# A change to a kernel

A Trainium2 kernel in raw Bass. Each change is traced through the code before it is run; then its result is given, and at the end why.

## The inputs

From the reference program:

~~~python
kernel_name = 'mk_xattn_ffn_d2_seqx_r2_c4c0eb'
~~~

The reference program's inputs, by name, type and shape:

~~~text
x: float32 [8, 512, 512]
ctx_768: float32 [8, 77, 384]
mask_1x1xSxS2_bk0: bool [1, 1, 512, 77]
mask_BxS2_bf1: bool [8, 77]
L0_xattn_ln_gamma: float32 [512]
L0_xattn_ln_beta: float32 [512]
L0_xattn_Wq: float32 [512, 1024]
L0_xattn_Wkv: float32 [384, 2048]
L0_xattn_Wo: float32 [1024, 512]
L0_xattn_bo: float32 [512]
L0_ffn_fast_b: float32 [16, 16]
L0_ffn_w_fc: float32 [2048, 512]
L0_ffn_w_proj: float32 [512, 2048]
L0_ffn_u: float32 [2048, 16]
L0_ffn_v: float32 [16, 512]
L0_ffn_gate: float32 []
L1_xattn_Wq: float32 [512, 512]
L1_xattn_Wk: float32 [384, 512]
L1_xattn_Wv: float32 [384, 512]
L1_xattn_Wo: float32 [512, 512]
L1_ffn_w1: float32 [2048, 512]
L1_ffn_conv_w: float32 [2048, 1, 3]
L1_ffn_conv_b: float32 [2048]
L1_ffn_w2: float32 [512, 2048]
~~~

## The kernel

This version passes the check below. Parts that the changes do not touch are left out, as marked.

~~~python
from contextlib import ExitStack
import concourse.bass as bass
from concourse import mybir
ALU = mybir.AluOpType
ACT = mybir.ActivationFunctionType
AX_X = mybir.AxisListType.X
F32 = mybir.dt.float32
F16 = mybir.dt.float16
BF16 = mybir.dt.bfloat16
U8 = mybir.dt.uint8
RMAX = bass.bass_isa.ReduceOp.max
RADD = bass.bass_isa.ReduceOp.add
P = 128
NSEQ, SEQ, DM = 8, 512, 512
NT = SEQ // P
KC = DM // P
NKEY, DCTX = 77, 384
CC = DCTX // P
NH = 16
HID = 2048
# ... lines 21 to 23 left out
TINY = 1e-30
MASKED = -1e30
ROUND = 12582912.0
# ... lines 27 to 29 left out
START = 1
ENGINES = ("sync", "gpsimd", "scalar", "vector", "tensor")
class Plan:
    def __init__(self, counter, name, lead, body, last, after=None):
# ... lines 34 to 37 left out
        self.base = after.total if after else {g: 0 for g in groups}
# ... lines 39 to 43 left out
    def before(self, part, b, product):
        names = [n for n, _ in self.lists[part]]
        at = names.index(product)
# ... lines 47 to 59 left out
class Space:
    def __init__(self, tensor, nbytes):
        self.tensor, self.nbytes, self.at = tensor, nbytes, 0
    def cut(self, shape, dtype, parts=P):
        n = 1
        for s in shape:
            n *= s
        width = 4 if dtype == F32 else (1 if dtype == U8 else 2)
        size = (n * width + 31) // 32 * 32
        v = self.tensor[0:parts, self.at // 2:(self.at + (n * width + 1) // 2 * 2) // 2]
        self.at += size
        assert self.at <= self.nbytes, (self.at, self.nbytes)
        if dtype != F16:
            v = v.bitcast(dtype)
        names = [chr(ord("a") + i) for i in range(len(shape))]
        if len(shape) > 1:
            v = v.rearrange(f"p ({' '.join(names)}) -> p {' '.join(names)}", **dict(zip(names[1:], shape[1:])))
        return v
def program(nc, d, out):
    ctx = ExitStack()
    with ctx:
        def sem(name):
            return ctx.enter_context(nc.semaphore(name))
        counters = []
        def counter(name):
            counters.append(sem(name))
            return counters[-1]
        W_BYTES, WORK_BYTES, TAIL0 = 57344, 95744, 3712
        x_sb = ctx.enter_context(nc.sbuf_tensor("x_sb", [P, NSEQ * NT, DM], F32))
        w_mem = ctx.enter_context(nc.sbuf_tensor("w_mem", [P, W_BYTES // 2], F16))
        work_mem = ctx.enter_context(nc.sbuf_tensor("work_mem", [P, WORK_BYTES // 2], F16))
        ctxT = ctx.enter_context(nc.sbuf_tensor("ctxT", [P, 2, CC, NSEQ * NKEY], F16))
        id16 = ctx.enter_context(nc.sbuf_tensor("id16", [P, P], F16))
        id32 = ctx.enter_context(nc.sbuf_tensor("id32", [P, P], F32))
# ... lines 94 to 96 left out
        consts = ctx.enter_context(nc.sbuf_tensor("consts", [P, 96], F32))
        cwb = ctx.enter_context(nc.sbuf_tensor("cwb", [P, 4 * MH], F32))
        psum = ctx.enter_context(nc.psum_tensor("psum", [P, 8, 512], F32))
        id_zero, id_done = sem("id_zero"), sem("id_done")
        amax_ctx = consts[:, 0:1]
        parts = {e: [] for e in ENGINES}
        def work():
            return Space(work_mem, WORK_BYTES)
        def weights():
            return Space(w_mem, W_BYTES)
        def bank16(i, n=1):
# ... lines 108 to 123 stand in the diff
                pool.memset(zero4[:], 0.0)
                pool.memset(epsilon[:], EPS)
                for m in (id16, id32):
                    pool.memset(m[:], 0.0).then_inc(id_zero, 1)
                pool.wait_ge(id_zero, 2)
# ... lines 129 to 197 stand in the diff
            def scalar(act):
                act.wait_ge(recs, 1)
                for i, (raw, w, _, _) in enumerate(mats):
                    act.activation(flat(w[:, 0]), flat(raw), ACT.Copy, scale=rec[:, i:i + 1]).then_inc(hi, 1)
            def vector(dve):
                steps = [0]
                def step(ins):
# ... lines 205 to 240 stand in the diff
                step(dve.tensor_tensor(sc_out, sc_out, top[:, i_o:i_o + 1], ALU.mult))
                dve.wait_ge(recs, 1)
                step(dve.tensor_scalar(qbias, qbias, rec[:, 0:1], None, ALU.mult))
                for i, (raw, w, _, _) in enumerate(mats):
                    dve.wait_ge(hi, i + 1)
# ... lines 246 to 252 stand in the diff
            with eng.Fori(0, NSEQ - 1) as b:
                body("body", b)
            body("last", NSEQ - 1)
# ... lines 256 to 260 left out
        norm_sems = [counter(f"norm_{n}") for n in ("stats", "meanvar", "rstd_step", "rstd", "xn")]
        norm_counts = {"sequences": 0, "steps": 0, "rstds": 0, "offsets": 0}
        class Norm:
            def __init__(self, space, double, tiles=NT, on_act=False):
# ... lines 265 to 282 left out
                self.stats_done, self.mv_done, self.rstd_steps, self.rstd_done, self.xn_done = norm_sems
            def statistics(self, dve, b):
                c = b + self.seqs
                for t in range(NT):
                    dve.bn_stats(self.stats[:, t, :], x_sb[:, b * NT + t, :]).then_inc(self.stats_done, 1)
                dve.wait_ge(self.stats_done, START + c * NT + NT)
                dve.memset(self.holder, 0.0)
                for t in range(NT):
                    dve.bn_aggr(self.mv[:, t, :], self.stats[:, t, :]).then_inc(self.mv_done, 1)
            def rstds(self, pool, b):
                c, n = b + self.seqs, 0
                rstds = self.rstds0 + b * self.per_rstds
                def step(ins):
                    nonlocal n
                    n += 1
                    ins.then_inc(self.rstd_steps, 1)
                    pool.wait_ge(self.rstd_steps, START + self.steps0 + b * self.per_steps + n)
                pool.wait_ge(self.mv_done, START + c * NT + NT)
                var = self.mv[:, :, 1]
                step(pool.tensor_tensor(self.t1, var, epsilon[:], ALU.add))
                if not self.double:
                    pool.tensor_tensor(self.rstd, self.t1, neghalf[:], ALU.pow).then_inc(self.rstd_done, 1)
                    if self.on_act:
                        self.offsets(pool, b)
                    return
                step(pool.tensor_tensor(self.t2, self.t1, neghalf[:], ALU.pow))
                step(pool.tensor_tensor(self.t1, self.t2, self.t2, ALU.mult))
                step(pool.tensor_tensor(self.t1, self.t1, var, ALU.mult))
                step(pool.tensor_tensor(self.t1, self.t1, epsilon[:], ALU.add))
                pool.tensor_tensor(self.t1, self.t1, neghalf[:], ALU.pow).then_inc(self.rstd_done, 1)
                pool.wait_ge(self.rstd_done, START + rstds + 1)
                pool.tensor_tensor(self.rstd, self.t1, self.t2, ALU.mult).then_inc(self.rstd_done, 1)
                if self.on_act:
                    self.offsets(pool, b)
# ... lines 317 to 323 left out
            def normalise(self, eng, b, t):
                if self.on_act:
                    eng.wait_ge(offset_steps, 2 * (b + self.seqs0) + 2)
                    eng.activation(self.xn[:, t % self.tiles, :], x_sb[:, b * NT + t, :], ACT.Identity,
                                   bias=self.offset[:, t:t + 1], scale=self.rstd[:, t:t + 1]).then_inc(self.xn_done, 1)
                    return
                self.wait_rstd(eng, b)
                eng.tensor_scalar(self.xn[:, t % self.tiles, :], x_sb[:, b * NT + t, :], self.mv[:, t, 0:1],
                                  self.rstd[:, t:t + 1], ALU.subtract, ALU.mult).then_inc(self.xn_done, 1)
# ... lines 333 to 337 left out
        offset_steps = sem("norm_offsets")
# ... lines 339 to 341 left out
        att_sems = {n: sem(f"att_{n}") for n in ATT}
# ... lines 343 to 347 left out
        def attention(L, D, w, mask):
            INNER = NH * D
            OC = INNER // P
            HPG = P // D
            GPB = 4 // HPG
            NU = 2 * NT
            OW = D if L == 0 else D + 1
            CPU = OC // 2
            s = work()
# ... lines 357 to 362 stand in the diff
            eT = s.cut([2, 2, 8, P], F16)
            mx, rinv, esum = (s.cut([2, 8], F32) for _ in range(3))
            o = s.cut([2, 4, P], F32)
            oT = s.cut([2, 2, OC, P], F16)
# ... lines 367 to 373 stand in the diff
            NK, NV = OC // 4, INNER // 512
            if L == 0:
                before_t = {0: ["wo"], 1: ["x2"], 2: ["wo"], 3: ["q1"], 4: ["wo"], 5: ["q3"], 6: ["wo"], 7: ["q6"]}
                after_t = {0: ["o", "x0"], 1: ["o", "x3"], 2: ["o"], 3: ["o", "q2"], 4: ["o"], 5: ["o", "q4"],
                           6: ["o", "q5"], 7: ["o", "q7"]}
                after_pv = {0: ["x1"], 1: ["q0"], 2: ["v0"], 4: ["k0"], 6: ["k1"], 7: ["v1"]}
            else:
                before_t = {0: ["wo"], 1: ["x2"], 2: ["wo"], 3: ["q0"], 4: ["wo"], 5: ["q1"], 6: ["wo"], 7: ["q3"]}
# ... lines 382 to 388 stand in the diff
                    if 0 <= at - back < NSEQ * NU:
                        made.append((kind, (at - back) // NU, (at - back) % NU))
                def fillers(names):
# ... lines 392 to 423 left out
            def tensor(pe):
# ... lines 425 to 465 left out
                def scores(b, u):
                    g0 = U0 + b * NU + u
# ... lines 468 to 480 left out
                def turn_e(b, u):
                    g0 = U0 + b * NU + u
# ... lines 483 to 488 left out
                def values(b, u):
                    g0 = U0 + b * NU + u
# ... lines 491 to 493 left out
                    pe.wait_ge(t_free, g0 + 1)
# ... lines 495 to 516 left out
                            n += 1
                    last.then_inc(f_full, 1)
                for it in turns:
# ... lines 520 to 525 stand in the diff
                                turn_e(b, i)
                            elif kind == "PV":
# ... lines 528 to 540 left out
            def scalar(act):
                def item_hi(p):
                    kind, b, i = p
                    act.wait_ge(f_full, item[p] + 1)
                    got = psum[:, bank(p), :]
# ... lines 546 to 560 left out
                    else:
                        t, j0 = (i // 2, 4 * (i % 2)) if L == 0 else (i, 0)
                        last = act.activation(oT[:, t % 2, 0, j0:j0 + 4, :], got.rearrange("p (j n) -> p j n", j=4),
                                              ACT.Copy)
                    last.then_inc(f_hi, 1)
                    if kind == "x" and i < NT - 2:
# ... lines 567 to 572 stand in the diff
                    g0 = U0 + b * NU + u
# ... lines 574 to 587 stand in the diff
                                for q_ in made:
                                    if q_[0] == "S":
                                        exponentials(q_[1], q_[2])
                        if n == 7 and it + 2 < NSEQ:
# ... lines 592 to 601 stand in the diff
                    m = mask[:, u // 2, :] if L == 0 else mask[:, b, :]
                    dve.wait_ge(s_full, g0 + 1)
                    dve.tensor_tensor(e[:, i].rearrange("p (a h) k -> p a h k", a=2),
                                      psum[:, 0:2, 0:4 * NKEY].rearrange("p a (h k) -> p a h k", h=4),
                                      m.unsqueeze(1).unsqueeze(1).to_broadcast([P, 2, 4, NKEY]),
                                      ALU.add).then_inc(s_free, 1)
                    dve.wait_ge(s_free, g0 + 1)
                    dve.tensor_reduce(mx[:, i], e[:, i], AX_X, ALU.max).then_inc(smax, 1)
                def sum_of_e(b, u):
                    g0 = U0 + b * NU + u
                    dve.wait_ge(sexp, g0 + 1)
                    dve.tensor_reduce(esum[:, g0 % 2], e[:, g0 % 2], AX_X, ALU.add).then_inc(summed, 1)
                    dve.wait_ge(summed, g0 + 1)
                    dve.reciprocal(rinv[:, g0 % 2], esum[:, g0 % 2]).then_inc(rec, 1)
                def turned_lo(b, u):
                    g0 = U0 + b * NU + u
                    dve.wait_ge(t_hi, g0 + 1)
                    dve.tensor_tensor(eT[0:NKEY, g0 % 2, 1].rearrange("p h n -> p (h n)"),
                                      psum[0:NKEY, 2:4, :].rearrange("p a n -> p (a n)"),
                                      eT[0:NKEY, g0 % 2, 0].rearrange("p h n -> p (h n)"),
                                      ALU.subtract).then_inc(t_free, 1)
                def divide(b, u):
                    g0 = U0 + b * NU + u
                    ov = psum[:, 4, 0:8 * OW].rearrange("p (a h x) -> p a h x", a=2, x=OW)
                    rv = rinv[:, g0 % 2].rearrange("p (a h) -> p a h", a=2)
                    dve.wait_ge(pv_full, g0 + 1)
                    if L == 1:
                        dve.reciprocal(rv, ov[:, :, :, D]).then_inc(rec, 1)
                    dve.wait_ge(rec, g0 + 1)
# ... lines 631 to 636 left out
                def item_lo(p):
                    kind, b, i = p
                    dve.wait_ge(f_hi, split[p] + 1)
                    got = psum[:, bank(p), :]
# ... lines 641 to 644 left out
                        last = dve.scalar_tensor_tensor(out=q[:, b % 2, 1, i, :], in0=got, scalar=w["qbias"][:, i:i + 1],
                                                        in1=q[:, b % 2, 0, i, :], op0=ALU.add, op1=ALU.subtract)
# ... lines 647 to 662 left out
                def add_to_x(p, b, t):
                    dve.wait_ge(f_full, item[p] + 1)
                    if L == 0:
                        dve.wait_ge(bo_added, BO0 + b * NT + t + 1)
                    xt = x_sb[:, b * NT + t, :]
# ... lines 668 to 676 stand in the diff
                            if p[0] == "S":
                                less_maximum(p[1], p[2])
# ... lines 679 to 683 left out
                                divide(p[1], p[2])
                            elif p[0] == "wo":
# ... lines 686 to 699 stand in the diff
                        pool.wait_ge(smax, g0 + 1)
                        pool.tensor_tensor(e[:, g0 % 2], e[:, g0 % 2],
                                           mx[:, g0 % 2].unsqueeze(2).to_broadcast([P, 8, NKEY]),
                                           ALU.subtract).then_inc(less, 1)
                        if L == 0 and n < NT:
                            xt = x_sb[:, it * NT + n, :]
# ... lines 706 to 714 stand in the diff
        tail = work()
        tail.at = WORK_BYTES - TAIL0
# ... lines 717 to 742 stand in the diff
            projT = sp_w.cut([MH, DM], F16)
            u_st = sp_w.cut([HID], BF16)
            v_rep = sp_w.cut([2, KC, P], F16)
            out_scale = sp_w.cut([DM], F32)
# ... lines 747 to 762 left out
            sums, scale, rscale = (small.cut([MH + KC], F32) for _ in range(3))
# ... lines 764 to 767 left out
            pj_scaled, pj_rounded = sem("prep_ffn0_proj_scaled"), sem("prep_ffn0_proj_rounded")
            u_fb_read, u_read, u_ready = (sem(f"prep_ffn0_{n}") for n in ("u_fb_read", "u_read", "u_ready"))
# ... lines 770 to 782 left out
            def sync(sp):
                for dst, src in ((uT[0:RANK], d["uT"]), (fb[0:RANK], d["fb"]),
                                 (vT, d["vT"].rearrange("(k p) n -> p k n", p=P)),
                                 (gate, d["gate"].to_broadcast([P, 1])), (sel, d["sel"])):
                    sp.dma_start(dst, src).then_inc(got, 16)
                sp.dma_start(raw_pj, d["w_proj"].rearrange("(m p) n -> p m n", p=P)).then_inc(got_pj, 16)
            def scalar(act):
# ... lines 790 to 802 left out
                for m in range(KC):
                    act.activation(raw_pj[:, m, :], raw_pj[:, m, :], ACT.Identity, bias=roundc,
                                   scale=rscale[:, MH + m:MH + m + 1]).then_inc(pj_rounded, 1)
# ... lines 806 to 859 left out
            def vector(dve):
                n = [0]
                def step(ins):
                    n[0] += 1
                    ins.then_inc(steps, 1)
                    dve.wait_ge(steps, n[0])
                step(dve.memset(roundc, ROUND))
                dve.wait_ge(got, 16 * 5)
                step(dve.tensor_reduce(rav, vT.rearrange("p k r -> p (k r)"), AX_X, ALU.max,
                                       apply_absolute_value=True))
                dve.tensor_copy(fb_rep[0:RANK], fb[0:RANK].unsqueeze(1).to_broadcast([RANK, 8, RANK])).then_inc(v_top, 1)
                dve.wait_ge(got_fc, 16)
                dve.tensor_reduce(sums[:, ACT_SUMS:MH], raw_fc[:, ACT_SUMS:MH, :], AX_X, ALU.add,
                                  apply_absolute_value=True)
# ... lines 874 to 1060 left out
                        dve.tensor_tensor(tmp[:, t, :], psum[:, 6 + t % 2, :], w["out_scale"], ALU.mult)\
# ... lines 1062 to 1086 left out
            def sync(sp):
                sp.dma_start(m8, d["mask1"].to_broadcast([P, NSEQ * NKEY])).then_inc(mask_in, 16)
            def vector(dve):
                dve.wait_ge(mask_in, 16)
                flat = mask.rearrange("p b k -> p (b k)")
                dve.tensor_copy(flat, m8).then_inc(steps, 1)
                dve.wait_ge(steps, 1)
                dve.tensor_scalar(flat, flat, 1.0, -MASKED, ALU.subtract, ALU.mult).then_inc(steps, 1)
                dve.wait_ge(steps, 2)
# ... lines 1096 to 1126 left out
            def sync(sp):
                for i in (6, 7):
                    sp.dma_start(place(i), source(i)).then_inc(got, 16)
# ... lines 1130 to 1151 left out
                def step(ins):
                    n[0] += 1
                    ins.then_inc(steps, 1)
                    dve.wait_ge(steps, n[0])
# ... lines 1156 to 1180 left out
        def ffn1(w):
# ... lines 1182 to 1192 left out
            YC, LB, FB = 6, 2, 4
# ... lines 1194 to 1234 left out
                def step(ins):
                    n[0] += 1
                    ins.then_inc(scales, 1)
                    dve.wait_ge(scales, START + seq * 3 + n[0])
# ... lines 1239 to 1383 left out
                    def step(ins):
                        n[0] += 1
                        ins.then_inc(hscale, 1)
                        dve.wait_ge(hscale, START + (b - 1) * 4 + n[0])
# ... lines 1388 to 1483 left out
            def gpsimd(pool):
                def lo(seq, t):
# ... lines 1486 to 1517 left out
            def sync(sp):
                for b in range(NSEQ):
                    sp.wait_ge(out_free, START + (b + 1) * NT)
                    sp.dma_start(out[b].rearrange("(t p) n -> p t n", p=P),
                                 x_sb[:, b * NT:(b + 1) * NT, :]).then_inc(stored, 16)
                sp.wait_ge(stored, 16 * NSEQ)
            for en, f in zip(ENGINES, (sync, gpsimd, scalar, vector, tensor)):
                parts[en].append(f)
        stored = sem("stored")
        meets = [0]
        met = sem("met")
        def meet():
            meets[0] += 1
            n = len(ENGINES) * meets[0]
            for e in ENGINES:
                def one(eng, n=n):
                    eng.drain().then_inc(met, 1)
# ... lines 1535 to 1546 stand in the diff
        meet()
# ... lines 1548 to 1554 stand in the diff
        beside_att1 = len(parts["sync"])
        attention(1, 32, w2, mask1)
# ... lines 1557 to 1564 left out
        def _(sp):
# ... lines 1566 to 1568 left out
        def _(pool):
# ... lines 1570 to 1572 left out
        def _(act):
# ... lines 1574 to 1576 left out
        def _(dve):
# ... lines 1578 to 1580 left out
        def _(pe):
# ... lines 1582 to 1615 left out
~~~

## The check

Each version is built for the chip and then run in the instruction-level simulator with its race detector on. The run must end, and the outputs must be finite and agree with the reference within bounds. A version can fail by a data race, a semaphore race, a deadlock, NaN or inf, wrong values, a read of memory that it has not written, or a refusal by the build. The simulator fills memory that was never written with NaN and refuses most reads of bytes that still belong to an earlier tile.

## Change 1, to the kernel above

~~~diff
--- before.py
+++ after.py
@@ -108,16 +108,16 @@
             return psum[:, i:i + n, :].rearrange("p b n -> p (b n)").bitcast(F16)\
                 .rearrange("p (j n) -> p j n", n=P)
         x_first, x_in = sem("x_first"), sem("x_in")
-        def load_x():
-            def sync(sp):
-                for b in range(NSEQ):
-                    sp.dma_start(x_sb[:, b * NT:(b + 1) * NT, :],
-                                 d["x"][b].rearrange("(t p) n -> p t n", p=P)).then_inc(x_in if b else x_first, 16)
-            parts["sync"].append(sync)
+        x_second, mask_in, mask_steps = sem("x_second"), sem("mask_in"), sem("mask_steps")
+        cleared0, scales_done = sem("att0_cleared"), sem("att0_score_scales")
+        att0_q1, att0_kbd, att0_v = [0], [None], [None]
+        def load_x(sp, b, done):
+            sp.dma_start(x_sb[:, b * NT:(b + 1) * NT, :],
+                         d["x"][b].rearrange("(t p) n -> p t n", p=P)).then_inc(done, 16)
+        def start_counters(sp):
+            for c in counters:
+                sp.sem_inc(c, START)
         def phase_start():
-            def sync(sp):
-                for c in counters:
-                    sp.sem_inc(c, START)
             def gpsimd(pool):
                 pool.memset(ones[:], 1.0)
                 pool.memset(neghalf[:], -0.5)
@@ -129,69 +129,246 @@
                 for m in (id16, id32):
                     pool.affine_select(out=m[:], in_=m[:], compare_op=ALU.not_equal, fill=1.0, base=0,
                                        pattern=[[-1, P]], channel_multiplier=1).then_inc(id_done, 1)
-            parts["sync"].append(sync)
             parts["gpsimd"].append(gpsimd)
         ahead = {}
         FFN0_END, FFN0_WEIGHTS_END = WORK_BYTES - 4 * KC * DM, 2 * (2 * KC * HID + HID + 2 * KC * P + 2 * DM)
-        def prepare_attention(L, D, first):
+        def prepare_att0():
+            L, D = 0, 64
+            INNER = NH * D
+            OC = INNER // P
+            sp_w = weights()
+            wq = sp_w.cut([2, KC, INNER], F16)
+            wkv = sp_w.cut([2, CC, 2 * INNER], F16)
+            wo = sp_w.cut([2, OC, DM], F16)
+            xr = Space(x_sb[:].rearrange("p t n -> p (t n)").bitcast(F16), NSEQ * NT * DM * 4)
+            xr.at = 2 * NT * DM * 4
+            raw_c = xr.cut([CC, NSEQ * NKEY], F32)
+            gam, bet, gs, rowmax = (xr.cut([KC], F32) for _ in range(4))
+            am, top = xr.cut([8], F32), xr.cut([8], F32)
+            xr.at = 3 * NT * DM * 4
+            raw_k, raw_v = xr.cut([CC, INNER], F32), xr.cut([CC, INNER], F32)
+            xr.at = 6 * NT * DM * 4
+            raw_q = xr.cut([KC, INNER], F32)
+            sp_o = work()
+            sp_o.at = att0_q1[0]
+            raw_o = sp_o.cut([OC, DM], F32)
+            rec, tops_k = consts[:, 8:13], consts[:, 13:18]
+            qbias = consts[:, 23:31]
+            sc_exp, sc_out = consts[:, 31:32], consts[:, 32:33]
+            got_q, got_c, got_k, got_v, got_o, tops, all_tops, recs, hi, lo, o_steps, o_lo, bias_mm, steps = (
+                sem(f"prep_att0_{n}") for n in (
+                    "wq_loaded", "ctx_loaded", "wk_loaded", "wv_loaded", "wo_loaded", "maxima", "all_maxima",
+                    "reciprocals", "hi", "lo", "wo_hi", "wo_lo", "bias_mm", "steps"))
+            LO_Q, LO_C, LO_K, LO_V = KC, KC + 1, KC + 2, KC + 3
+            HI_O = KC + 4
+            wk = wkv[:, :, :, 0:INNER]
+            wv = wkv[:, :, :, INNER:2 * INNER]
+            n_steps = [0]
+            def sync(sp):
+                sp.dma_start(raw_q, d["L0_wq"].rearrange("(k p) n -> p k n", p=P)).then_inc(got_q, 16)
+                sp.dma_start(gam, d["gamma"]).then_inc(got_q, 16)
+                sp.dma_start(bet, d["beta"]).then_inc(got_q, 16)
+                load_x(sp, 0, x_first)
+                sp.dma_start(raw_c, d["ctxT"].rearrange("(k p) n -> p k n", p=P)).then_inc(got_c, 16)
+                for raw, got, c in ((raw_k, got_k, 0), (raw_v, got_v, INNER)):
+                    sp.dma_start(raw, d["L0_wkv"][:, c:c + INNER].rearrange("(k p) n -> p k n", p=P)).then_inc(got, 16)
+                sp.dma_start(m8, d["mask0"].rearrange("(t p) k -> p t k", p=P)).then_inc(mask_in, 16)
+                load_x(sp, 1, x_second)
+                sp.dma_start(raw_o, d["L0_wo"].rearrange("(k p) n -> p k n", p=P)).then_inc(got_o, 16)
+                sp.dma_start(bo_b, d["bo"].rearrange("(a n) -> a n", a=1).to_broadcast([P, DM])).then_inc(bo_in, 16)
+            def load_rest(sp):
+                sp.wait_ge(bias_mm, 1)
+                sp.wait_ge(lo, LO_V)
+                for b in (6, 7, 3, 4, 5):
+                    load_x(sp, b, x_in)
+                sp.wait_ge(recs, 4)
+                sp.wait_ge(steps, done_steps[0])
+                load_x(sp, 2, x_in)
+            def tensor(pe):
+                pe.wait_ge(got_q, 48)
+                for j in range(INNER // P):
+                    for k in range(KC):
+                        last = pe.matmul(psum[:, 0, j:j + 1], raw_q[:, k, j * P:(j + 1) * P], bet[:, k:k + 1],
+                                         start=(k == 0), stop=(k == KC - 1))
+                last.then_inc(bias_mm, 1)
+            def clear(pool):
+                for i in range(2):
+                    pool.memset(att0_kbd[0][:, i].rearrange("p a j h k -> p (a j h k)"), 0.0).then_inc(cleared0, 1)
+                    pool.memset(att0_v[0][:, i].rearrange("p a h x -> p (a h x)"), 0.0).then_inc(cleared0, 1)
+            def all_maxima(pool, i, a, n):
+                pool.wait_ge(tops, i)
+                pool.partition_all_reduce(top[:, a:a + n], am[:, a:a + n], P, RMAX).then_inc(all_tops, 1)
+            def lo_of_wo(pool):
+                pool.wait_ge(hi, HI_O)
+                pool.tensor_tensor(wo[:, 1], raw_o, wo[:, 0], ALU.subtract).then_inc(o_lo, 1)
+            def step(dve, ins):
+                n_steps[0] += 1
+                ins.then_inc(steps, 1)
+                dve.wait_ge(steps, n_steps[0])
+            def maxima_of_q(dve):
+                dve.wait_ge(got_q, 48)
+                step(dve, dve.tensor_reduce(rowmax, raw_q, AX_X, ALU.max, apply_absolute_value=True))
+                dve.tensor_reduce(am[:, 1:2], rowmax, AX_X, ALU.max)
+                dve.tensor_reduce(am[:, 2:3], bet, AX_X, ALU.max, apply_absolute_value=True)
+                step(dve, dve.tensor_tensor(rowmax, rowmax, gam, ALU.mult))
+                dve.tensor_reduce(am[:, 0:1], rowmax, AX_X, ALU.max, apply_absolute_value=True).then_inc(tops, 1)
+            def reciprocal_of_q(dve):
+                dve.wait_ge(all_tops, 1)
+                step(dve, dve.scalar_tensor_tensor(out=top[:, 1:2], in0=top[:, 1:2], scalar=0.5, in1=top[:, 2:3],
+                                                   op0=ALU.mult, op1=ALU.mult))
+                step(dve, dve.tensor_tensor(top[:, 0:1], top[:, 0:1], top[:, 1:2], ALU.max))
+                step(dve, dve.tensor_scalar(tops_k[:, 0:1], top[:, 0:1], TINY, None, ALU.max))
+                step(dve, dve.reciprocal(rec[:, 0:1], tops_k[:, 0:1]))
+                dve.tensor_scalar(gs, gam, rec[:, 0:1], None, ALU.mult).then_inc(recs, 1)
+                dve.wait_ge(bias_mm, 1)
+                step(dve, dve.tensor_scalar(qbias, psum[:, 0, 0:INNER // P], rec[:, 0:1], None, ALU.mult))
+            def hi_of_q(act):
+                act.wait_ge(recs, 1)
+                for k in range(KC):
+                    act.activation(wq[:, 0, k, :], raw_q[:, k, :], ACT.Copy, scale=gs[:, k:k + 1]).then_inc(hi, 1)
+            def lo_of_q(dve):
+                dve.wait_ge(recs, 1)
+                for k in range(KC):
+                    dve.wait_ge(hi, k + 1)
+                    dve.scalar_tensor_tensor(out=wq[:, 1, k, :], in0=raw_q[:, k, :], scalar=gs[:, k:k + 1],
+                                             in1=wq[:, 0, k, :], op0=ALU.mult, op1=ALU.subtract).then_inc(lo, 1)
+            def maximum_of(dve, raw, got, i):
+                dve.wait_ge(got, 16)
+                return dve.tensor_reduce(am[:, i:i + 1], raw.rearrange("p c n -> p (c n)"), AX_X, ALU.max,
+                                         apply_absolute_value=True)
+            def reciprocals(dve, i, a, n):
+                dve.wait_ge(all_tops, i)
+                step(dve, dve.tensor_scalar(tops_k[:, a - 2:a - 2 + n], top[:, a:a + n], TINY, None, ALU.max))
+                dve.reciprocal(rec[:, a - 2:a - 2 + n], tops_k[:, a - 2:a - 2 + n]).then_inc(recs, 1)
+            def hi_of(act, raw, w, i, r):
+                act.wait_ge(recs, r)
+                act.activation(w[:, 0], raw, ACT.Copy, scale=rec[:, i - 2:i - 1]).then_inc(hi, 1)
+            def lo_of(dve, raw, w, i, r, n):
+                dve.wait_ge(recs, r)
+                dve.wait_ge(hi, n)
+                dve.scalar_tensor_tensor(out=w[:, 1], in0=raw, scalar=rec[:, i - 2:i - 1], in1=w[:, 0],
+                                         op0=ALU.mult, op1=ALU.subtract).then_inc(lo, 1)
+            def scaled_wo(act):
+                act.wait_ge(recs, 4)
+                act.activation(wo[:, 0], raw_o, ACT.Copy, scale=rec[:, 4:5]).then_inc(o_steps, 1)
+                act.wait_ge(o_steps, 1)
+                act.activation(raw_o, raw_o, ACT.Copy, scale=rec[:, 4:5]).then_inc(hi, 1)
+            def score_scales(dve):
+                dve.wait_ge(recs, 2)
+                dve.tensor_copy(amax_ctx, tops_k[:, 1:2])
+                step(dve, dve.tensor_tensor(sc_exp, tops_k[:, 2:3], tops_k[:, 1:2], ALU.mult))
+                dve.scalar_tensor_tensor(out=sc_exp, in0=tops_k[:, 0:1], scalar=float(D) ** -0.5, in1=sc_exp,
+                                         op0=ALU.mult, op1=ALU.mult).then_inc(scales_done, 1)
+            def out_scale(dve):
+                step(dve, dve.tensor_tensor(sc_out, tops_k[:, 3:4], tops_k[:, 1:2], ALU.mult))
+                step(dve, dve.tensor_tensor(sc_out, sc_out, tops_k[:, 4:5], ALU.mult))
+                done_steps[0] = n_steps[0]
+                rows_of_mask(dve, sc_out)
+            def vector_after(p, dve):
+                if p == ("x", 0, NT - 1):
+                    maximum_of(dve, raw_c, got_c, 3)
+                elif p == ("q", 0, 0):
+                    maximum_of(dve, raw_k, got_k, 4).then_inc(tops, 1)
+                elif p == ("q", 0, 1):
+                    maximum_of(dve, raw_v, got_v, 5).then_inc(tops, 1)
+                elif p == ("q", 0, 2):
+                    reciprocals(dve, 2, 3, 2)
+                    score_scales(dve)
+                elif p == ("q", 0, 3):
+                    lo_of(dve, raw_c, ctxT[:], 3, 2, LO_C)
+                elif p == ("q", 0, 4):
+                    lo_of(dve, raw_k, wk, 4, 2, LO_K)
+                elif p == ("q", 0, 5):
+                    reciprocals(dve, 3, 5, 1)
+                elif p == ("q", 0, 6):
+                    lo_of(dve, raw_v, wv, 5, 3, LO_V)
+                elif p == ("q", 0, 7):
+                    mask_rows(dve)
+                elif p == ("k", 0, 1):
+                    maximum_of(dve, raw_o, got_o, 6).then_inc(tops, 1)
+                elif p == ("v", 0, 0):
+                    reciprocals(dve, 4, 6, 1)
+                elif p == ("v", 0, 1):
+                    out_scale(dve)
+            def scalar_after(p, act):
+                if p == ("q", 0, 2):
+                    hi_of(act, raw_c, ctxT[:], 3, 2)
+                elif p == ("q", 0, 3):
+                    hi_of(act, raw_k, wk, 4, 2)
+                elif p == ("q", 0, 5):
+                    hi_of(act, raw_v, wv, 5, 3)
+                elif p == ("v", 0, 1):
+                    scaled_wo(act)
+            def tensor_before(p, pe):
+                if p == ("q", 0, 0):
+                    pe.wait_ge(lo, LO_Q)
+                elif p == ("k", 0, 0):
+                    pe.wait_ge(lo, LO_K)
+                elif p == ("v", 0, 0):
+                    pe.wait_ge(lo, LO_V)
+                elif p == ("wo", 0, 0):
+                    pe.wait_ge(o_lo, 1)
+            def scalar_before(p, act):
+                if p == ("q", 0, 0):
+                    act.wait_ge(steps, qbias_step[0])
+                elif p in (("k", 0, 0), ("v", 0, 0)):
+                    act.wait_ge(cleared0, 4)
+                elif p == ("q", 1, 0):
+                    act.wait_ge(o_lo, 1)
+            def vector_start(dve, statistics):
+                maxima_of_q(dve)
+                statistics()
+                reciprocal_of_q(dve)
+                qbias_step[0] = n_steps[0]
+                lo_of_q(dve)
+            def gpsimd_start(pool, rstds):
+                clear(pool)
+                all_maxima(pool, 1, 0, 3)
+                rstds(0)
+                all_maxima(pool, 2, 3, 2)
+                all_maxima(pool, 3, 5, 1)
+                rstds(1)
+                all_maxima(pool, 4, 6, 1)
+                lo_of_wo(pool)
+            done_steps, qbias_step = [29], [11]
+            parts["sync"].append(sync)
+            parts["tensor"].append(tensor)
+            return dict(wq=wq, wkv=wkv, wo=wo, qbias=qbias, sc_exp=sc_exp, sc_out=sc_out, vector_after=vector_after,
+                        scalar_after=scalar_after, tensor_before=tensor_before, scalar_before=scalar_before,
+                        vector_start=vector_start, gpsimd_start=gpsimd_start, hi_of_q=hi_of_q, load_rest=load_rest)
+        def prepare_attention(L, D):
             INNER = NH * D
             OC = INNER // P
             sp_w, sp_r = weights(), work()
             wq = sp_w.cut([2, KC, INNER], F16)
             wkv = sp_w.cut([2, CC, 2 * INNER], F16)
             wo = sp_w.cut([2, OC, DM], F16)
-            if first:
-                raw_q = sp_r.cut([KC, INNER], F32)
-                raw_kv = sp_r.cut([CC, 2 * INNER], F32)
-            else:
-                pre, pre_w = work(), weights()
-                pre.at, pre_w.at = FFN0_END, FFN0_WEIGHTS_END
-                raw_q = pre.cut([KC, INNER], F32)
-                raw_kv = pre_w.cut([CC, 2 * INNER], F32)
+            pre, pre_w = work(), weights()
+            pre.at, pre_w.at = FFN0_END, FFN0_WEIGHTS_END
+            raw_q = pre.cut([KC, INNER], F32)
+            raw_kv = pre_w.cut([CC, 2 * INNER], F32)
             raw_o = sp_r.cut([OC, DM], F32)
-            raw_c = sp_r.cut([CC, NSEQ * NKEY], F32) if first else None
-            gam, bet = sp_r.cut([KC], F32), sp_r.cut([KC], F32)
-            base = 8 if first else 40
+            base = 40
             am, top, rec = (consts[:, base + 5 * i:base + 5 * i + 5] for i in range(3))
             qbias = consts[:, base + 15:base + 23]
             sc_exp, sc_out = consts[:, base + 23:base + 24], consts[:, base + 24:base + 25]
             name = f"prep_att{L}"
-            got_q, got_kv, got_c, got_o, scaled, tops, all_tops, recs, hi, bias_mm, consts_done = (
+            got_q, got_kv, got_o, tops, all_tops, recs, hi, consts_done = (
                 sem(f"{name}_{n}") for n in
-                ("wq_loaded", "wkv_loaded", "ctx_loaded", "wo_loaded", "gamma", "maxima", "all_maxima", "reciprocals",
-                 "hi", "bias_mm", "consts"))
-            mats = [(raw_q, wq, got_q, 48 if first else 16), (raw_kv, wkv, got_kv, 16 if first else 32)] + \
-                ([(raw_c, ctxT[:], got_c, 16)] if first else []) + [(raw_o, wo, got_o, 16)]
+                ("wq_loaded", "wkv_loaded", "wo_loaded", "maxima", "all_maxima", "reciprocals", "hi", "consts"))
+            mats = [(raw_q, wq, got_q, 16), (raw_kv, wkv, got_kv, 32), (raw_o, wo, got_o, 16)]
             n = len(mats)
             i_o = n - 1
             def flat(ap):
                 return ap.rearrange("p a b -> p (a b)")
             def load_qkv(sp):
                 sp.dma_start(raw_q, d[f"L{L}_wq"].rearrange("(k p) n -> p k n", p=P)).then_inc(got_q, 16)
-                if first:
-                    sp.dma_start(gam, d["gamma"]).then_inc(got_q, 16)
-                    sp.dma_start(bet, d["beta"]).then_inc(got_q, 16)
-                    sp.dma_start(raw_kv, d["L0_wkv"].rearrange("(k p) n -> p k n", p=P)).then_inc(got_kv, 16)
-                else:
-                    for i, m in enumerate(("L1_wk", "L1_wv")):
-                        sp.dma_start(raw_kv[:, :, i * INNER:(i + 1) * INNER],
-                                     d[m].rearrange("(k p) n -> p k n", p=P)).then_inc(got_kv, 16)
+                for i, m in enumerate(("L1_wk", "L1_wv")):
+                    sp.dma_start(raw_kv[:, :, i * INNER:(i + 1) * INNER],
+                                 d[m].rearrange("(k p) n -> p k n", p=P)).then_inc(got_kv, 16)
             def sync(sp):
-                if first:
-                    load_qkv(sp)
-                    sp.dma_start(raw_c, d["ctxT"].rearrange("(k p) n -> p k n", p=P)).then_inc(got_c, 16)
-                    sp.dma_start(bo_b, d["bo"].rearrange("(a n) -> a n", a=1)
-                                 .to_broadcast([P, DM])).then_inc(bo_in, 16)
                 sp.dma_start(raw_o, d[f"L{L}_wo"].rearrange("(k p) n -> p k n", p=P)).then_inc(got_o, 16)
             ahead[f"att{L}"] = load_qkv
-            def tensor(pe):
-                if first:
-                    pe.wait_ge(got_q, 48)
-                    for j in range(INNER // P):
-                        for k in range(KC):
-                            last = pe.matmul(psum[:, 0, j:j + 1], raw_q[:, k, j * P:(j + 1) * P], bet[:, k:k + 1],
-                                             start=(k == 0), stop=(k == KC - 1))
-                    last.then_inc(bias_mm, 1)
             def gpsimd(pool):
                 pool.wait_ge(tops, 1)
                 pool.partition_all_reduce(top[:, 0:n], am[:, 0:n], P, RMAX).then_inc(all_tops, 1)
@@ -205,36 +382,15 @@
                     steps[0] += 1
                     ins.then_inc(consts_done, 1)
                     dve.wait_ge(consts_done, steps[0])
-                if first:
-                    for i in (1, 2):
-                        dve.wait_ge(mats[i][2], mats[i][3])
-                        dve.tensor_reduce(am[:, i:i + 1], flat(mats[i][0]), AX_X, ALU.max, apply_absolute_value=True)
-                    dve.wait_ge(got_q, 48)
-                    dve.wait_ge(bias_mm, 1)
-                    step(dve.tensor_copy(qbias, psum[:, 0, 0:INNER // P]))
-                    for k in range(KC):
-                        dve.tensor_scalar(raw_q[:, k, :], raw_q[:, k, :], gam[:, k:k + 1], None,
-                                          ALU.mult).then_inc(scaled, 1)
-                    dve.wait_ge(scaled, KC)
-                    step(dve.tensor_reduce(am[:, 4:5], qbias, AX_X, ALU.max, apply_absolute_value=True))
-                else:
-                    step(dve.memset(qbias, 0.0))
+                step(dve.memset(qbias, 0.0))
                 for i, (raw, w, got, loads) in enumerate(mats):
-                    if first and i in (1, 2):
-                        continue
                     dve.wait_ge(got, loads)
                     ins = dve.tensor_reduce(am[:, i:i + 1], flat(raw), AX_X, ALU.max, apply_absolute_value=True)
                 step(ins)
-                if first:
-                    ins = dve.tensor_tensor(am[:, 0:1], am[:, 0:1], am[:, 4:5], ALU.max)
-                else:
-                    ins = dve.tensor_copy(am[:, 4:5], am[:, 0:1])
-                ins.then_inc(tops, 1)
+                dve.tensor_copy(am[:, 4:5], am[:, 0:1]).then_inc(tops, 1)
                 dve.wait_ge(all_tops, 1)
                 step(dve.tensor_scalar(top[:, 0:n], top[:, 0:n], TINY, None, ALU.max))
                 dve.reciprocal(rec[:, 0:n], top[:, 0:n]).then_inc(recs, 1)
-                if first:
-                    step(dve.tensor_copy(amax_ctx, top[:, 2:3]))
                 step(dve.tensor_tensor(sc_out, top[:, 1:2], amax_ctx, ALU.mult))
                 step(dve.scalar_tensor_tensor(out=sc_exp, in0=top[:, 0:1], scalar=float(D) ** -0.5, in1=sc_out,
                                               op0=ALU.mult, op1=ALU.mult))
@@ -246,7 +402,7 @@
                     ins = dve.scalar_tensor_tensor(out=flat(w[:, 1]), in0=flat(raw), scalar=rec[:, i:i + 1],
                                                    in1=flat(w[:, 0]), op0=ALU.mult, op1=ALU.subtract)
                 step(ins)
-            for e, f in zip(ENGINES, (sync, gpsimd, scalar, vector, tensor)):
+            for e, f in zip(ENGINES[0:4], (sync, gpsimd, scalar, vector)):
                 parts[e].append(f)
             return dict(wq=wq, wkv=wkv, wo=wo, qbias=qbias, sc_exp=sc_exp, sc_out=sc_out)
         def each_sequence(eng, body):
@@ -357,6 +513,7 @@
             norm = Norm(s, double=(L == 0), tiles=2, on_act=True)
             kbd = s.cut([2, 2, OC, HPG, NKEY], F16)
             v = s.cut([2, 2, NH, OW], F16)
+            att0_q1[0] = s.at + 2 * 2 * OC * SEQ
             q = s.cut([2, 2, OC, SEQ], F16)
             xT = s.cut([2, KC, SEQ], F16)
             e = s.cut([2, 8, NKEY], F32)
@@ -367,7 +524,10 @@
             assert s.at <= (WORK_BYTES - TAIL0 if L == 0 else ATT1_END), s.at
             (s_full, s_free, smax, less, sexp, summed, t_full, t_hi, t_free, pv_full, rec, pv_free, f_full, f_hi, f_free,
              bo_added) = (att_sems[n] for n in ATT)
-            cleared = sem(f"att{L}_cleared")
+            cleared = sem(f"att{L}_cleared") if L else None
+            if L == 0:
+                att0_kbd[0], att0_v[0] = kbd, v
+                w = prepare_att0()
             wq, wkv, wo = w["wq"], w["wkv"], w["wo"]
             first3 = ((0, 0), (0, 1), (1, 0))
             U0, BO0 = att_done["units"], att_done["bo"]
@@ -382,7 +542,11 @@
                 after_t = {0: ["o", "x0"], 2: ["o"], 4: ["o"], 5: ["q2"], 6: ["o"]}
                 after_pv = {0: ["x1"], 1: ["x3"], 2: ["v0"], 3: ["k0"]}
             STATS = 3 if L == 0 else 5
+            LEAD_ITEMS = [["x0", "x1", "x2", "x3"], ["q0", "q1"], ["q2", "q3"], ["q4", "q5"], ["q6", "q7"], ["k0", "k1"],
+                          ["v0"], ["v1"]]
             def products(it, n):
+                if L == 0 and it == -1:
+                    return [(name[0], 0, int(name[1])) for name in LEAD_ITEMS[n]]
                 at = it * NU + n
                 made = []
                 def unit(kind, back):
@@ -520,6 +684,8 @@
                     for n in range(NU):
                         for p in products(it, n):
                             kind, b, i = p
+                            if L == 0:
+                                w["tensor_before"](p, pe)
                             if kind == "S":
                                 scores(b, i)
                             elif kind == "T":
@@ -567,6 +733,8 @@
                         norm.normalise(act, b, i + 2)
                 def exponentials(b, u):
                     g0 = U0 + b * NU + u
+                    if L == 0 and g0 == 0:
+                        act.wait_ge(scales_done, 1)
                     act.wait_ge(less, g0 + 1)
                     act.activation(e[:, g0 % 2], e[:, g0 % 2], ACT.Exp, scale=w["sc_exp"]).then_inc(sexp, 1)
                 def turned_hi(b, u):
@@ -574,14 +742,20 @@
                     act.wait_ge(t_full, g0 + 1)
                     act.activation(eT[0:NKEY, g0 % 2, 0].rearrange("p h n -> p (h n)"),
                                    psum[0:NKEY, 2:4, :].rearrange("p a n -> p (a n)"), ACT.Copy).then_inc(t_hi, 1)
+                if L == 0:
+                    w["hi_of_q"](act)
                 norm.normalise(act, 0, 0)
                 norm.normalise(act, 0, 1)
                 for it in turns:
                     for n in range(NU):
                         made = products(it, n)
                         for p in made:
+                            if L == 0:
+                                w["scalar_before"](p, act)
                             if p in split:
                                 item_hi(p)
+                            if L == 0:
+                                w["scalar_after"](p, act)
                             if p[0] == "T":
                                 turned_hi(p[1], p[2])
                             if p[0] == "T" or (p[0] == "S" and p[1:] == (0, 0)):
@@ -592,10 +766,11 @@
                             norm.normalise(act, it + 2, 0)
                             norm.normalise(act, it + 2, 1)
             def vector(dve):
-                dve.memset(kbd.rearrange("p i a j h k -> p (i a j h k)"), 0.0)
-                for i in range(2):
-                    dve.memset(v[:, i, 0].rearrange("p h x -> p (h x)"), 1.0)
-                    dve.memset(v[:, i, 1].rearrange("p h x -> p (h x)"), 0.0).then_inc(cleared, 1)
+                if L:
+                    dve.memset(kbd.rearrange("p i a j h k -> p (i a j h k)"), 0.0)
+                    for i in range(2):
+                        dve.memset(v[:, i, 0].rearrange("p h x -> p (h x)"), 1.0)
+                        dve.memset(v[:, i, 1].rearrange("p h x -> p (h x)"), 0.0).then_inc(cleared, 1)
                 def less_maximum(b, u):
                     g0 = U0 + b * NU + u
                     i = g0 % 2
@@ -668,9 +843,13 @@
                     dve.scalar_tensor_tensor(out=xt, in0=psum[:, bank(p), :],
                                              scalar=out_rows[:, t:t + 1] if L == 0 else w["sc_out"], in1=xt,
                                              op0=ALU.mult, op1=ALU.add).then_inc(f_free, 1)
+                def statistics():
+                    dve.wait_ge(x_first, 16)
+                    norm.statistics(dve, 0)
                 if L == 0:
-                    dve.wait_ge(x_first, 16)
-                norm.statistics(dve, 0)
+                    w["vector_start"](dve, statistics)
+                else:
+                    norm.statistics(dve, 0)
                 for it in turns:
                     for n in range(NU):
                         for p in products(it, n):
@@ -686,14 +865,22 @@
                                 add_to_x(p, p[1], p[2])
                             else:
                                 item_lo(p)
+                            if L == 0:
+                                w["vector_after"](p, dve)
                         if n == STATS and it + 2 < NSEQ:
                             if L == 0 and it == -1:
-                                dve.wait_ge(x_in, 16 * (NSEQ - 1))
+                                dve.wait_ge(x_second, 16)
+                            elif L == 0 and it == 0:
+                                dve.wait_ge(x_in, 16 * (NSEQ - 2))
                             norm.wait_tiles(dve, it + 1)
                             norm.statistics(dve, it + 2)
             def gpsimd(pool):
-                norm.rstds(pool, 0)
-                norm.rstds(pool, 1)
+                if L == 0:
+                    w["gpsimd_start"](pool, lambda b: norm.rstds(pool, b))
+                    pool.wait_ge(bo_in, 16)
+                else:
+                    norm.rstds(pool, 0)
+                    norm.rstds(pool, 1)
                 for it in range(NSEQ):
                     for n in range(NU):
                         g0 = U0 + it * NU + n
@@ -706,9 +893,11 @@
                             pool.tensor_tensor(xt, xt, bo_b, ALU.add).then_inc(bo_added, 1)
                         if n == STATS and it + 2 < NSEQ:
                             norm.rstds(pool, it + 2)
-            def nothing(sp):
-                pass
-            for en, f in zip(ENGINES, (nothing, gpsimd, scalar, vector, tensor)):
+            def sync(sp):
+                if L == 0:
+                    start_counters(sp)
+                    w["load_rest"](sp)
+            for en, f in zip(ENGINES, (sync, gpsimd, scalar, vector, tensor)):
                 parts[en].append(f)
         bo_in = sem("bo_in")
         ATT1_END = WORK_BYTES - 3 * KC * HID - 2 * NSEQ * 4 * NKEY
@@ -717,26 +906,20 @@
         m8, mask0 = tail.cut([NT, NKEY], U8), tail.cut([NT, NKEY], F32)
         out_rows, rany = tail.cut([NT], F32), tail.cut([NT], F32)
         bo_b = tail.cut([DM], F32)
-        def prepare_mask(sc_out):
-            mask_in, steps = sem("mask_in"), sem("mask_steps")
-            def sync(sp):
-                sp.dma_start(m8, d["mask0"].rearrange("(t p) k -> p t k", p=P)).then_inc(mask_in, 16)
-            def vector(dve):
-                n = [0]
-                def step(ins):
-                    n[0] += 1
-                    ins.then_inc(steps, 1)
-                    dve.wait_ge(steps, n[0])
-                dve.wait_ge(mask_in, 16)
-                dve.wait_ge(bo_in, 16)
-                step(dve.tensor_copy(mask0, m8))
-                step(dve.tensor_reduce(out_rows, mask0, AX_X, ALU.max))
-                step(dve.reciprocal(rany, out_rows))
-                step(dve.tensor_tensor(out_rows, out_rows, rany, ALU.mult))
-                step(dve.tensor_scalar(out_rows, out_rows, 1.0, sc_out, ALU.subtract, ALU.add))
-                step(dve.tensor_scalar(mask0, mask0, 1.0, -MASKED, ALU.subtract, ALU.mult))
-            parts["sync"].append(sync)
-            parts["vector"].append(vector)
+        mask_count = [0]
+        def mask_step(dve, ins):
+            mask_count[0] += 1
+            ins.then_inc(mask_steps, 1)
+            dve.wait_ge(mask_steps, mask_count[0])
+        def mask_rows(dve):
+            dve.wait_ge(mask_in, 16)
+            mask_step(dve, dve.tensor_copy(mask0, m8))
+            dve.tensor_reduce(out_rows, mask0, AX_X, ALU.max)
+            mask_step(dve, dve.tensor_scalar(mask0, mask0, 1.0, -MASKED, ALU.subtract, ALU.mult))
+        def rows_of_mask(dve, sc_out):
+            mask_step(dve, dve.reciprocal(rany, out_rows))
+            mask_step(dve, dve.tensor_tensor(out_rows, out_rows, rany, ALU.mult))
+            mask_step(dve, dve.tensor_scalar(out_rows, out_rows, 1.0, sc_out, ALU.subtract, ALU.add))
         def prepare_ffn0():
             sp_w, sp_r = weights(), work()
             fcT = sp_w.cut([KC, HID], F16)
@@ -1535,12 +1718,8 @@
                     eng.wait_ge(met, n)
                 parts[e].append(one)
         phase_start()
-        w0 = prepare_attention(0, 64, True)
-        prepare_mask(w0["sc_out"])
-        load_x()
-        meet()
+        attention(0, 64, None, mask0)
         beside_att0 = len(parts["sync"])
-        attention(0, 64, w0, mask0)
         meet()
         w1 = prepare_ffn0()
         parts["sync"].insert(beside_att0, ahead["ffn0"])
@@ -1548,7 +1727,7 @@
         beside_ffn0 = len(parts["sync"])
         ffn0(w1)
         meet()
-        w2 = prepare_attention(1, 32, False)
+        w2 = prepare_attention(1, 32)
         parts["sync"].insert(beside_ffn0, ahead["att1"])
         mask1 = prepare_mask1()
         meet()
~~~

### Trace

1. Hunks in order.
 a. `load_x` becomes a call per sequence. `start_counters(sp)` leaves `phase_start`. `x_second` and `scales_done` are new, and `mask_in`, `mask_steps` and `cleared0` are now allocated here.
 b. `prepare_att0` is new. Raw weights sit in unused sequences of `x_sb`, `raw_o` sits in `q[:, 1]`, and new semaphores `steps`, `lo`, `hi`, `recs`, `tops`, `o_lo`, `bias_mm` appear. `prepare_attention` loses its `first` branches.
 c. `attention` for L=0 calls `prepare_att0`, adds `LEAD_ITEMS`, and puts hooks before and after items on tensor, scalar and vector.
 d. Clearing of `kbd` and `v` for L=0 moves to Pool. Statistics wait on `x_second`, then on `x_in` 16*6.
 e. `nothing` becomes a `sync` with `start_counters` and `load_rest`.
 f. `prepare_mask` is split into `mask_rows` and `rows_of_mask`. One `meet()` and the separate preparation phase disappear.

2. Do the raw areas overlap live data? One sequence takes NT*DM*4 = 8192 bytes. `raw_c` is 3*616*4 = 7392 bytes at sequence 2, then four 32-byte and two 32-byte cuts, ending at 7584, under 8192. `raw_k` and `raw_v` take 12288 each, filling sequences 3 to 5. `raw_q` takes 16384, sequences 6 and 7. `load_x` 0 and 1 touch none of them. No overlap.

3. Is `raw_o` inside `q[:, 1]`? `att0_q1[0] = s.at + 2 * 2 * OC * SEQ` adds 16384 bytes, exactly one buffer of `q`, and `raw_o` is 8*512*4 = 16384. The writer of `q` for sequence 1 is held by `elif p == ("q", 1, 0): act.wait_ge(o_lo, 1)`, and `o_lo` follows the last read. The Vector write of the low half follows `f_hi`. Closed by that wait.

4. Counts of `hi`: 4 for q, then context 5, wk 6, wv 7, wo 8. `HI_O = KC + 4` = 8 agrees. `lo`: 4, 5, 6, 7, and `LO_V = KC + 3` = 7 agrees. `recs`: 1 from `gs`, then 2, 3, 4 from `reciprocals`. `tops`: 1 for q, 2 after raw_k, 3 after raw_v, 4 after raw_o. All agree.

5. START without the `meet()`: can a wait pass without the increment by sync? `dve.wait_ge(self.stats_done, START + c * NT + NT)` is 5 at sequence 0, with four increments by Vector and one by sync, so all are needed. Pool's `mv_done` wait of 5 could be met by a fifth `bn_aggr`, but Vector reaches statistics of sequence 1 only after items that need `xn`, hence `offset_steps`, hence Pool past this wait. The sync queue reaches `start_counters` after DMA issues only, with no wait ahead of it. Closed by that chain.

6. `load_rest`: `sp.wait_ge(bias_mm, 1)` and `sp.wait_ge(lo, LO_V)` cover the readers of raw_q, raw_k and raw_v. Tensor's read is in `bias_mm`, and Scalar's reads are in `hi`, which Vector waited on. Then come `sp.wait_ge(recs, 4)` and `sp.wait_ge(steps, done_steps[0])` before sequence 2 is overwritten. What number is `done_steps[0]`? It starts as `done_steps, qbias_step = [29], [11]` and is replaced only inside `out_scale`, when the vector part is traced.

7. The steps are counted in the order of the vector code. `maxima_of_q`: the reduce into `rowmax` (1) and `rowmax * gam` (2). The three other reduces are not stepped. `reciprocal_of_q`: `top[:, 1:2]` (3), `top[:, 0:1]` (4), `tops_k` (5), `reciprocal` (6), `qbias` (7). So `qbias_step[0] = n_steps[0]` stores 7. After q2: `reciprocals(dve, 2, 3, 2)` (8) and `score_scales` (9). After q5: (10). After v0: (11). `out_scale`: (12) and (13). The total is 13. No other code increments this `steps`, since the mask uses `mask_steps`.

8. Which values do the waits carry? The engine bodies stand as `def _(sp)`, `def _(pool)`, `def _(act)`, `def _(dve)`, `def _(pe)`. If each body is traced where it stands, `load_rest` and `scalar_before` read the lists before the vector body assigns them: 29 on sync and 11 on Scalar. The lines between these headers are left out; nothing printed traces the vector part earlier.

9. Run with 11. Scalar does `hi_of_q`, normalises tiles 0 and 1, then takes x0 to x3 of `LEAD_ITEMS[0]`. At trip n=1 the first item is q(0,0), and `act.wait_ge(steps, qbias_step[0])` asks for 11 ahead of `item_hi(p)`. Vector has finished `vector_start` with `steps` = 7, does the low halves of x0 to x3 and `maximum_of(raw_c)`, then meets q(0,0): `dve.wait_ge(f_hi, split[p] + 1)`. That `f_hi` comes from the Scalar item behind the wait. The eighth step lies after q(0,2) on Vector. Scalar waits for Vector and Vector for Scalar, on every schedule.

10. Run with 29 on sync, taken alone: `steps` ends at 13, so sync never issues `load_x(sp, 2, x_in)`. The wait `dve.wait_ge(x_in, 16 * (NSEQ - 2))` needs six loads and gets five, so Vector stops at it=0. This is a second, independent hang.

11. Remaining places. Same-engine visibility on Vector: the last reduce reads `rowmax` after a stepped write, and `tops_k` is stepped before `reciprocal`. The Trainium skill's VectorE page warns that a same-engine read-after-write needs a semaphore, and the steps supply it here. `out_rows` is reduced unstepped, but the following `mask_step` stands between it and `reciprocal`. PSUM bank 0 holds the bias product; `qbias` is read before any score is issued. `cleared0` reaches 4 from two trips of two memsets, matching `act.wait_ge(cleared0, 4)`. Pool instructions touch no PSUM. The target of `ahead["ffn0"]` is left out and is not judged.

12. The memory plan and most counts hold. The fault met first is the wait for 11 where only 7 steps can have happened, then the wait for 29 where 13 exist. Both rest on the printed order of the bodies, scalar and sync ahead of vector. The forecast is a deadlock at the first q item; the remaining doubt is whether the left-out lines trace the vector part beforehand.

Verdict before the run: it deadlocks (chance of passing: 14 in 100).

### Result

The version failed with a semaphore race.

~~~text
SemaphoreRace: PE (I-7296) waits for semaphore $113 norm_xn >= 2, which can be met by SP (I-67) (incremented it to 1), Activation (I-995) (incremented it to 2) and also by Activation (I-995) (incremented it to 2), Activation (I-997) (incremented it to 3): on hardware the wait may pass after either.
~~~

## Trying a fix

PE's wait norm_xn >= 2 is START plus one tile. The message meets it by SP I-67 and Activation I-995, or by Activation I-995 and I-997 with SP's increment outstanding: the first two `norm.normalise` calls. I-997 is ordered after neither that wait nor SP's increment. The change moved `start_counters` into attention's `sync` and removed the `meet()` that held every engine behind it. Step 5 argued from mv_done and sync's position, which give no such order. The repair must place all START increments before the first counted work: Vector's statistics, which Pool, Scalar and PE follow. The removed `meet()` likely also protected PE's identities, so PE gets an `id_done` wait. Steps 9 and 10 already name the stale 11 and 29; those become 7 and 13.

~~~diff
--- before.py
+++ after.py
@@ -111,4 +111,5 @@
         x_second, mask_in, mask_steps = sem("x_second"), sem("mask_in"), sem("mask_steps")
         cleared0, scales_done = sem("att0_cleared"), sem("att0_score_scales")
+        started = sem("counters_started")
         att0_q1, att0_kbd, att0_v = [0], [None], [None]
         def load_x(sp, b, done):
@@ -186,4 +187,5 @@
                 load_x(sp, 2, x_in)
             def tensor(pe):
+                pe.wait_ge(id_done, 2)
                 pe.wait_ge(got_q, 48)
                 for j in range(INNER // P):
@@ -331,5 +333,5 @@
                 all_maxima(pool, 4, 6, 1)
                 lo_of_wo(pool)
-            done_steps, qbias_step = [29], [11]
+            done_steps, qbias_step = [13], [7]
             parts["sync"].append(sync)
             parts["tensor"].append(tensor)
@@ -845,4 +847,5 @@
                                              op0=ALU.mult, op1=ALU.add).then_inc(f_free, 1)
                 def statistics():
+                    dve.wait_ge(started, 1)
                     dve.wait_ge(x_first, 16)
                     norm.statistics(dve, 0)
@@ -897,4 +900,5 @@
                 if L == 0:
                     start_counters(sp)
+                    sp.drain().then_inc(started, 1)
                     w["load_rest"](sp)
             for en, f in zip(ENGINES, (sync, gpsimd, scalar, vector, tensor)):
~~~

SP's drain raises `started` after every START increment. Vector's statistics wait for it, and `mv_done`, `offset_steps` and `norm_xn` carry that order to Pool, Scalar and PE, so the second tile's increment follows SP's. The counts 7 and 13 match the steps, removing the hang behind the race. No wait forms a cycle, since SP reaches the drain before `load_rest`. The remaining risk is another ordering lost with the `meet()` in left-out lines. Chance of passing: 70 in 100.

The patched version failed with a data race.

~~~text
RaceCondition: Single-core race (core 0)
WRITE(work_mem) without proper synchronization with prior op READ(work_mem) which is DVE instruction #60, but this WRITE is only synchronized with DVE instructions through #59.
Prior Instruction I-3397 : DVE TensorReduce wait:S[mask_steps]>=1 out=[dt.float32@work_mem_set+23400:[[23936, 128], [1, 4]]] in=[dt.float32@work_mem_set+23088:[[23936, 128], [77, 4], [1, 77]]] op=AluOpType.max axis=AxisListType.X 
Current Instruction I-3398 : DVE TensorScalarPtr out=[dt.float32@work_mem_set+23088:[[23936, 128], [1, 308]]] in=[dt.float32@work_mem_set+23088:[[23936, 128], [1, 308]], 1, 1000000000000000000000000000000] op0=AluOpType.subtract reverse0=False op1=AluOpType.mult reverse1=False apply_transpose=False is_tensor_scalar_addr=False is_scalar_tensor_tensor=False is_tensor_tensor_scan=False negate_second_output=False  update:S[mask_steps]++1
~~~

### A second try, on top of the first

The first fault is gone, and so is the wait for 11: `mask_rows` runs only after q(0,7). A fault that these hid now shows. DVE instruction #60, I-3397, is the reduce into `out_rows`, which reads `mask0`; I-3398 is the `tensor_scalar` that overwrites `mask0` in place. Between them stands no wait: the wait for mask_steps >= 1 covers the copy, #59, alone. The old `prepare_mask` stepped this reduce, and the change dropped that step. Step 11 weighed only `out_rows` and missed `mask0`. The reduce must complete before the overwrite, so it becomes a `mask_step`; the counter is Vector's own and its count follows the calls. `maxima_of_q` also overwrites `rowmax` after an unstepped reduce, and this run accepted it.

~~~diff
--- before.py
+++ after.py
@@ -919,5 +919,5 @@
             dve.wait_ge(mask_in, 16)
             mask_step(dve, dve.tensor_copy(mask0, m8))
-            dve.tensor_reduce(out_rows, mask0, AX_X, ALU.max)
+            mask_step(dve, dve.tensor_reduce(out_rows, mask0, AX_X, ALU.max))
             mask_step(dve, dve.tensor_scalar(mask0, mask0, 1.0, -MASKED, ALU.subtract, ALU.mult))
         def rows_of_mask(dve, sc_out):
~~~

Vector now waits for the reduce before it overwrites `mask0`, as the earlier code did. The later `mask_steps` counts rise by one on their own, and no other printed line waits on them. The remaining preparation after q(0,7), the reloads behind 13 steps and the handover of `q[:, 1]` have not yet run, so another hidden ordering fault is the main risk. Chance of passing: 72 in 100.

The patched version passed the check.

The check now passes, with 7 and 13 as the step counts waited for; the patched version was not run on a chip. The `started` wait and the stepped reduce cure the two reported races. The `id_done` wait is a guess at left-out lines, and no run tested it alone. The first try said that all START increments must come before the first counted work; for the reported wait it was enough that the second tile's increment come after SP's. Given up are two overlaps: Vector's first statistics now wait behind sync's DMA issues, and PE's bias product behind the identities.

## Why change 1 failed

A wait is safe when the increment it does not count is ordered after the wait, or after every increment that it counted. Scalar's second tile had order after the first tile, but not after START. `phase_start` followed by `meet()` used to supply it.

The second fault has its own rule: in the checker, a Vector write over bytes that an earlier Vector instruction reads through another access pattern needs a wait or an explicit drain between the two. For `rowmax` in `maxima_of_q`, the runs accepted the overwrite without one. The step around the reduce in `prepare_mask` used to give it.

For the first race only the checker objects: either set contains tile 0's write, and the Trainium skill's PSUM page gives ScalarE's queue as strict FIFO, so a late START only delays PE.

The trace in hindsight. Step 5 went wrong. It tested `stats_done` and `mv_done` and ended "Closed by that chain", assuming that the other norm counters followed. Scalar's `normalise` waits on `offset_steps` alone, and "xn" is last in the list of `norm_sems`, so the chain could prove START for the earlier counters and still not for that one. "No wait ahead of it" on sync is not an order for another engine.

Steps 7 to 10 counted 7 and 13, and the patched version passes with them. The hang that they foretold was not run, since the first patch mended both numbers together, and it rests on the left-out lines not tracing the vector part first. Step 12's claim that the wait for 11 is the fault met first was false: PE waits for the first normalised tile before any q item.

Step 11 followed `out_rows` from the unstepped reduce to its next reader and stopped there. The same reduce also reads `mask0`, which the next line overwrites, and the second run reported exactly that.

To carry over. When a barrier between offset increments and a phase is removed, check each offset semaphore separately: for each wait on it, every increment that the wait does not count, but that could meet it in place of one that it counts, must be ordered after the wait, or after START and the other increments that it counts. A chain proved for one counter does not cover a counter raised later on the same queue. When a step is dropped from an instruction, check what it reads as well as what it writes.
